# A change to a kernel

A Trainium2 kernel in raw Bass. Each change is traced through the code before it is run; then its result is given, and at the end why.

## The inputs

The reference program's inputs, by name, type and shape:

~~~text
x: float32 [4, 512, 512]
ctx_2048: float32 [4, 1601, 512]
L0_attn_Wi: float32 [512, 512]
L0_attn_Wf: float32 [512, 512]
L0_attn_Wg: float32 [512, 512]
L0_attn_Wo: float32 [512, 512]
L0_attn_gnorm_w: float32 [512]
L0_xattn_Wq: float32 [512, 512]
L0_xattn_Wk: float32 [512, 512]
L0_xattn_Wv: float32 [512, 512]
L0_ffn_w_ln1: float32 [512]
L0_ffn_wq: float32 [512, 512]
L0_ffn_bq: float32 [512]
L0_ffn_wk: float32 [512, 512]
L0_ffn_bk: float32 [512]
L0_ffn_wv: float32 [512, 512]
L0_ffn_bv: float32 [512]
L0_ffn_wo: float32 [512, 512]
L0_ffn_w_ln2: float32 [512]
L0_ffn_w_router: float32 [512, 8]
L0_ffn_w_gate_e: float32 [8, 512, 352]
L0_ffn_w_up_e: float32 [8, 512, 352]
L0_ffn_w_down_e: float32 [8, 352, 512]
L0_ffn_w_sh_gate: float32 [512, 1408]
L0_ffn_w_sh_up: float32 [512, 1408]
L0_ffn_w_sh_down: float32 [1408, 512]
L0_ffn_w_sh_eg: float32 [512, 1]
~~~

## The kernel

This version passes the check below. Parts that the changes do not touch are left out, as marked.

~~~python
import math
from contextlib import ExitStack
import numpy as np
import concourse.bass as bass
from concourse import mybir
F32 = mybir.dt.float32
F32R = mybir.dt.float32r
BF16 = mybir.dt.bfloat16
ALU = mybir.AluOpType
ACT = mybir.ActivationFunctionType
AX_X = mybir.AxisListType.X
P = 128
B, T, H = 4, 512, 512
KC = H // P
TT = T // P
# ... lines 16 to 18 left out
CT = -(-CTX // P)
LAST = CTX - (CT - 1) * P
HH = XH // 2
HG = 4
NG = HH // HG
SPLIT_ROWS = 6 * XD
SH, SD = 16, 32
NEXP, MI, SI = 8, 352, 1408
# ... lines 27 to 32 left out
    def __init__(self, eng, sem, base=0):
        self.eng, self.sem, self.base, self.n = eng, sem, base, 0
# ... lines 35 to 54 left out
    def sem(self, *names):
        got = [self.nc.alloc_semaphore(self.tag + n) for n in names]
        self.sems += got
        return got if len(got) > 1 else got[0]
# ... lines 59 to 69 left out
    def tile(self, name, at, *shape, dt=F32):
        assert at % 8 == 0 and at + math.prod(shape) <= self.columns
        return self.nc.alloc_sbuf_tensor_at(f"{self.name}_{name}", [P, *shape], dt, offset=self.offset + 4 * at)[:]
def identities(nc, ident, ident16):
    with ExitStack() as stack:
# ... lines 75 to 77 left out
        def _(pool):
# ... lines 79 to 83 left out
def product3(pe, out, lhs_hi, lhs_lo, rhs_hi, rhs_lo, chunks, first=True, last=True):
    terms = [(a, b) for c in range(chunks) for a, b in ((lhs_hi, rhs_hi), (lhs_hi, rhs_lo), (lhs_lo, rhs_hi))]
    for i, (a, b) in enumerate(terms):
        c = i // 3
        mm = pe.matmul(out, a(c), b(c), start=first and i == 0, stop=last and i == len(terms) - 1)
    return mm
def keep_busy(pe, dst, ident, times):
    for _ in range(times):
# ... lines 92 to 96 left out
class CrossStart:
    LOADED, SPLIT, MEANS, ROOTS = 4, 2, 3, 2
    def __init__(self, E):
        U = KC * H
# ... lines 101 to 113 left out
    def tile(self, t):
        return one(self.X[:, bass.ds(self.row(t), 1), :])
# ... lines 116 to 139 left out
def hgrn(nc, X, ident, d):
    with ExitStack() as stack:
        m = Memory(nc, stack, "r_")
        U = KC * H
        E = Region(nc, m, "E", 16 * U + 2 * UNIT_BUFS * XH)
# ... lines 145 to 150 left out
        ahead = CrossStart(E)
# ... lines 152 to 169 left out
        _, bank = m.banks()
# ... lines 171 to 197 left out
        def _(sp):
# ... lines 199 to 224 left out
            for n in range(ahead.LOADED):
                sp.dma_start(ahead.c_raw[:, n], d["ctxT"][0, n].rearrange("p (k t) -> p k t", k=KC)).then_inc(s_c[n], 16)
# ... lines 227 to 229 left out
        def _(pool):
# ... lines 231 to 262 left out
            for i in range(ahead.ROOTS):
                pool.wait_ge(s_qms, i + 1)
                pool.tensor_tensor(ahead.rr[:, i], ahead.ms[:, i], half[:], ALU.pow).then_inc(s_qr, 1)
        @block.scalar
        def _(act):
            def split_piece(i, t):
                act.wait_ge(s_piece[i % 2 * KC + t], 32 if i == 2 else 16)
                act.activation(w_hi[i][:, :, t * P:(t + 1) * P], raw_piece(i, t), ACT.Copy).then_inc(s_whi, 1)
            def split_w(i):
                act.wait_ge(s_wo, 16)
                act.activation(w_hi[i][:], w_raw[i % 2][:], ACT.Copy).then_inc(s_whi, 1)
# ... lines 274 to 278 left out
            for k in range(KC):
                act.wait_ge(s_xk[k], 16)
                act.activation(x_hi[:, 1, k], x_raw[:, k], ACT.Copy).then_inc(s_xhi0, 1)
            for i, t in PIECES[1:8]:
                split_piece(i, t)
            def split_x(b):
# ... lines 285 to 287 left out
                act.activation(x_hi[:, (b + 1) % 2], x_raw[:], ACT.Copy).then_inc(s_xhi, 1)
# ... lines 289 to 295 left out
            def high_queries(j):
# ... lines 297 to 299 left out
                act.activation(ahead.wq_hi[:, ks], w_raw[0][:, ks], ACT.Copy).then_inc(s_wqhi, 1)
            for n in range(B * KC):
# ... lines 302 to 317 left out
                if n == 3 * KC:
                    for i in range(TT):
                        act.wait_ge(s_xt, i + 1)
                        act.activation(x_hi[:, 1, :, i * P:(i + 1) * P], ss_bank[:].rearrange("p (k t) -> p k t", k=KC), ACT.Copy).then_inc(s_xthi, 1)
                if n == B * KC - 1:
                    act.wait_ge(s_kv, 16)
                    act.wait_ge(s_gate, GATES * B)
                    act.activation(ahead.w_hi[:, :, 0:H], w_raw[1][:], ACT.Copy).then_inc(s_kvhi, 1)
# ... lines 326 to 328 left out
                act.activation(o_hi[:, t, :], og[:, n % 2, :], ACT.Copy).then_inc(s_ohi, 1)
# ... lines 330 to 332 left out
            for i in range(TT):
                act.wait_ge(s_q, i + 1)
                act.activation(ahead.raw[:, i], query_bank[i], ACT.Copy).then_inc(s_qraw, 1)
                if i == 1:
                    for n in range(ahead.SPLIT):
                        act.wait_ge(s_c[n], 16)
                        act.wait_ge(s_gate, GATES * B)
                        act.activation(ahead.c_hi[:, n], ahead.c_raw[:, n], ACT.Copy).then_inc(s_chi, 1)
        @block.vector
        def _(dve):
            dve.memset(ones[:], 1.0).then_inc(s_const, 1)
            own = Count(dve, s_dve)
            def split_piece(i, t):
                ts = slice(t * P, (t + 1) * P)
                dve.wait_ge(s_whi, split_before(i, t))
                dve.tensor_tensor(w_lo[i][:, :, ts], raw_piece(i, t), w_hi[i][:, :, ts], ALU.subtract).then_inc(s_wlo, 1)
            split_piece(0, 0)
            for k in range(KC):
                dve.wait_ge(s_xhi0, k + 1)
                dve.tensor_tensor(x_lo[:, 1, k], x_raw[:, k], x_hi[:, 1, k], ALU.subtract).then_inc(s_xlo0, 1)
            for i, t in PIECES[1:8]:
                split_piece(i, t)
            def split_w(i):
                dve.wait_ge(s_whi, len(PIECES) + 1)
                dve.tensor_tensor(w_lo[i][:], w_raw[i % 2][:], w_hi[i][:], ALU.subtract).then_inc(s_wlo, 1)
            def split_x(b):
                dve.wait_ge(s_xhi, b)
                dve.tensor_tensor(x_lo[:, (b + 1) % 2], x_raw[:], x_hi[:, (b + 1) % 2], ALU.subtract).then_inc(s_xlo, 1)
            def low_queries(j):
                ks = slice(j * KC // 2, (j + 1) * KC // 2)
                dve.wait_ge(s_wqhi, j + 1)
                dve.tensor_tensor(ahead.wq_lo[:, ks], w_raw[0][:, ks], ahead.wq_hi[:, ks], ALU.subtract).then_inc(s_wqlo, 1)
# ... lines 365 to 386 left out
            def low_part(n):
                dve.wait_ge(s_ohi, n + 1)
                dve.tensor_tensor(o_lo[:, n % KC, :], og[:, n % 2, :], o_hi[:, n % KC, :], ALU.subtract).then_inc(s_olo, 1)
            def mean_square(i):
# ... lines 391 to 395 left out
                dve.tensor_scalar(ahead.ms[:, i], red[:], 1.0 / XD, 1e-6, ALU.mult, ALU.add).then_inc(s_qms, 1)
            def low_weights(ks):
                dve.wait_ge(s_kvhi, 1)
                for k in ks:
                    dve.tensor_tensor(ahead.w_lo[:, k, 0:H], w_raw[1][:, k], ahead.w_hi[:, k, 0:H], ALU.subtract).then_inc(s_kvlo, 1)
            def low_context(n):
                dve.wait_ge(s_chi, n + 1)
                dve.tensor_tensor(ahead.c_lo[:, n], ahead.c_raw[:, n], ahead.c_hi[:, n], ALU.subtract).then_inc(s_clo, 1)
            def residual(b):
# ... lines 405 to 412 left out
                for t in range(TT):
                    dve.wait_ge(s_y, b * TT + t + 1)
                    dve.scalar_tensor_tensor(X[:, b * TT + t], y_bank[t % 2], rr[:, t:t + 1], X[:, b * TT + t], ALU.mult, ALU.add).then_inc(s_z, 1)
                    if b == 2:
                        ts = slice(t * P, (t + 1) * P)
                        dve.wait_ge(s_xthi, t + 1)
                        dve.tensor_tensor(x_lo[:, 1, :, ts], ss_bank[:].rearrange("p (k t) -> p k t", k=KC), x_hi[:, 1, :, ts], ALU.subtract).then_inc(s_xtlo, 1)
# ... lines 420 to 457 left out
        def _(pe):
# ... lines 459 to 482 left out
            def project(b):
# ... lines 484 to 488 left out
                for t in range(TT):
                    last = pe.matmul(ss_bank[:, t:t + 1], sumsq[:, 1, t * P:(t + 1) * P], ones[:], start=t == 0, stop=True, skip_group_check=True)
                last.then_inc(s_ss, 1)
# ... lines 492 to 509 left out
            def query(i):
# ... lines 511 to 519 left out
                product3(pe, query_bank[i], lambda c: x_hi[:, 1, c, ts], lambda c: x_lo[:, 1, c, ts],
                         lambda c: ahead.wq_hi[:, c, :], lambda c: ahead.wq_lo[:, c, :], KC).then_inc(s_q, 1)
# ... lines 522 to 541 left out
class Timeline:
# ... lines 543 to 558 left out
        at = {p.index: p for p in self.items}
# ... lines 560 to 579 left out
    def job_of(self, kind, i):
        if kind == "Q":
            return i // TT * self.JPB + i % TT
        h, lt = divmod(i, CT)
# ... lines 584 to 589 left out
    def unit_of(self, kind, i):
        if kind == "Q":
            return i // TT * self.UPB + i % TT
        h, lt = divmod(i, CT)
# ... lines 594 to 602 left out
    def softmax(self):
# ... lines 604 to 676 left out
        self.ahead = put_at["T", B * self.UPB - 1] + 2
        for h in range(1, 2 * B):
            last = put_at["T", self.unit_of("KV", h * CT + CT - 1)]
# ... lines 680 to 683 left out
def cross_attention(nc, X, regions, first, begun, ident, d):
# ... lines 685 to 689 left out
    CB, PB, RB, VB = 4, 3, 4, 6
# ... lines 691 to 698 left out
    with ExitStack() as stack:
        m = Memory(nc, stack, "c_")
        R, S, A, Q = regions
        sw_hi, sw_lo, h_hi, h_lo, qk_hi, qk_lo = first
# ... lines 703 to 714 left out
        at = PB * HG * T
# ... lines 716 to 758 left out
        s_qb, s_turned, s_sin, s_cos, s_rot, s_qkhi, s_qklo = m.sem("qb", "turned", "sin", "cos", "rot", "qkhi", "qklo")
# ... lines 760 to 768 left out
        def _(sp):
            def store_keys(piece):
                _, h, first, tiles = line.parts(piece.i)
# ... lines 772 to 777 left out
            def store_values(piece):
                n = piece.i
                h, lt = divmod(n, CT)
                sp.wait_ge(s_v, n + 1)
                sp.dma_start(vd[h // 2, :, lt, h % 2 * HH * VW:(h % 2 + 1) * HH * VW], vt[:, v_buf(n)].rearrange("p h e -> p (h e)")).then_inc(s_vst[v_buf(n)], 16)
# ... lines 783 to 786 left out
            def store(piece):
                if piece.kind == "T" and line.parts(piece.i)[0] == "K":
                    store_keys(piece)
                if piece.kind == "KV":
                    h, lt = divmod(piece.i, CT)
# ... lines 792 to 800 left out
            def load_quad(q, first, last, s_done):
# ... lines 802 to 813 left out
                sp.dma_start(vq[:, buf, first:last].rearrange("p l h e -> p l (h e)"), vd[b, :, first:last, g * HG * VW:(g + 1) * HG * VW]).then_inc(s_done, 16)
# ... lines 815 to 817 left out
                for i, x in pairs:
                    rows = kd[b, c, x * XD:(x + 2) * XD, :, first * P:last * P].rearrange("p r n -> (p r) n")
                    for a in range(2):
                        sp.dma_start(kq[a:P:2, buf, i, first * P:last * P].bitcast(F32), rows).then_inc(s_done, 16)
# ... lines 822 to 859 left out
        def _(pool):
# ... lines 861 to 865 left out
            def split(job):
                _, n = line.kind_of(job)
# ... lines 868 to 871 left out
                pool.tensor_tensor(c_lo[:, job % 2], c_raw[:, n % CB], c_hi[:, job % 2], ALU.subtract).then_inc(s_clo, 1)
# ... lines 873 to 882 left out
            for piece in line.items:
# ... lines 884 to 900 left out
                if piece.kind == "A" and piece.i % line.QUARTERS == line.QUARTERS - 1:
# ... lines 902 to 915 left out
                    pool.tensor_tensor(qk_lo[:, step, i], rot[:, i], qk_hi[:, step, i], ALU.subtract).then_inc(s_qklo, 1)
        @block.scalar
        def _(act):
            def high_part(n):
# ... lines 920 to 923 left out
                act.activation(c_hi[:, job % 2], c_raw[:, n % CB], ACT.Copy).then_inc(s_chi, 1)
# ... lines 925 to 927 left out
            for n in range(line.EARLY):
                if n == 4:
                    act.wait_ge(s_w, 16)
                    act.activation(w_hi[:, :, H:2 * H], w_raw[:], ACT.Copy).then_inc(s_whi, 1)
# ... lines 932 to 935 left out
                unit, src = line.unit_of("KV", n), bank_of(piece)
# ... lines 937 to 939 left out
                act.activation(raw[:, unit % RB, n % CT % 2 * HD:n % CT % 2 * HD + HD], src[:, 0:HD], ACT.Copy).then_inc(s_k, 1)
                if v_stored(n):
                    act.wait_ge(s_vst[v_buf(n)], 16 * v_stored(n))
                act.activation(vt[:, v_buf(n), :, 0:XD], src[:, HD:H].rearrange("p (h e) -> p h e", e=XD), ACT.Copy).then_inc(s_v, 1)
# ... lines 944 to 950 left out
        def _(dve):
            own = Count(dve, s_own)
            heads = lambda ap: ap.rearrange("p (h e) -> p h e", e=XD)
            def mean_square(unit):
                w = width(unit)
                n = w // XD
                src = raw[:, unit % RB, 0:w]
# ... lines 958 to 964 left out
            def normalise(unit):
                w = width(unit)
                dve.wait_ge(s_r, unit + 1)
                src = heads(raw[:, unit % RB, 0:w])
                dve.tensor_tensor(src, src, rr[:, unit % RB, 0:w // XD].unsqueeze(2).to_broadcast([P, w // XD, XD]), ALU.mult).then_inc(s_kn, 1)
            def split_low(n):
                job = line.job_of("KV", n)
                dve.wait_ge(s_chi, n + 1)
                dve.tensor_tensor(c_lo[:, job % 2], c_raw[:, n % CB], c_hi[:, job % 2], ALU.subtract).then_inc(s_clo, 1)
            def low_weights(i):
                ks = slice(i * KC // 2, (i + 1) * KC // 2)
                dve.wait_ge(s_whi, 1)
                dve.tensor_tensor(w_lo[:, ks, H:2 * H], w_raw[:, ks], w_hi[:, ks, H:2 * H], ALU.subtract).then_inc(s_wlo, 1)
            def take(piece, early, units):
                i, src = piece.i, bank_of(piece)
                if piece.kind != "KV" or not early:
                    dve.wait_ge(s_put, piece.index + 1)
                if piece.kind == "X":
# ... lines 983 to 988 left out
                    dve.tensor_tensor(c_lo[:, job % 2], chunks, c_hi[:, job % 2], ALU.subtract).then_inc(s_x, 1)
                if piece.kind == "Q" and i >= TT:
                    unit = line.unit_of("Q", i)
                    dve.wait_ge(s_put, turned_before(unit))
                    dve.tensor_copy(raw[:, unit % RB], src[:]).then_inc(s_q, 1)
                    dve.wait_ge(s_q, i + 1)
                if piece.kind == "KV" and not early:
# ... lines 996 to 999 left out
                    dve.tensor_copy(raw[:, unit % RB, at:at + HD], src[:, 0:HD]).then_inc(s_k, 1)
                    if v_stored(i):
                        dve.wait_ge(s_vst[v_buf(i)], 16 * v_stored(i))
                    dve.tensor_copy(vt[:, v_buf(i), :, 0:XD], heads(src[:, HD:H])).then_inc(s_v, 1)
                if piece.kind == "KV" and early and 2 <= i < line.EARLY - 2:
                    split_low(i + 2)
                if piece.kind == "T":
# ... lines 1007 to 1022 left out
                    dve.tensor_tensor(lo, chunks, hi, ALU.subtract).then_inc(s_t, 1)
                if piece.kind == "O":
                    b, g = divmod(i, NQ)
                    turned = src[:].rearrange("p (t g e) -> p t g e", t=TT, g=HG)
# ... lines 1027 to 1034 left out
                if piece.kind == "H":
                    dve.wait_ge(s_small, 32)
                    dve.tensor_scalar(h_hi[:, i, :], src[:], w1[:, i:i + 1], None, ALU.mult).then_inc(s_hhi, 1)
                    dve.wait_ge(s_hhi, i + 1)
                    dve.scalar_tensor_tensor(h_lo[:, i, :], src[:], w1[:, i:i + 1], h_hi[:, i, :], ALU.mult, ALU.subtract).then_inc(s_hlo, 1)
                if piece.kind == "A" and i % line.QUARTERS == line.QUARTERS - 1:
# ... lines 1041 to 1045 left out
                    dve.tensor_scalar(qk[:, i], src[:], bqk[:, i, step:step + 1], None, ALU.add).then_inc(s_qb, 1)
# ... lines 1047 to 1065 left out
            def self_attention_ahead(j):
# ... lines 1067 to 1073 left out
                if 4 <= j < 7:
                    dve.wait_ge(s_shi, j - 3)
                    dve.tensor_tensor(sw_lo[j - 4], staged[j - 4], sw_hi[j - 4], ALU.subtract).then_inc(s_slo, 1)
# ... lines 1077 to 1124 left out
        def _(pe):
# ... lines 1126 to 1136 left out
            def put(piece):
                i, dst = piece.i, bank_of(piece)
# ... lines 1139 to 1218 left out
            for k in range(BLOCKS):
                for u in range(3 * k, min(3 * k + 3, UNITS)):
                    scores(u)
                for t in line.sums[k][0:1 if line.split_pair[k] else 2]:
                    weighted(t)
                if line.fill[k]:
                    put(line.fill[k])
                if line.split_pair[k]:
# ... lines 1227 to 1233 stand in the diff
    w_lo = [R.tile(f"s_lo{i}", (2 * i + 1) * KC * H, KC, H, dt=F32R) for i in range(3)]
    h_hi, h_lo = (S.tile(f"s_h{i}", i * KC * T, KC, T, dt=F32R) for i in range(2))
    qk_hi, qk_lo = (Q.tile(f"s_qk{i}", i * 4 * T, 2, 2, T, dt=F32R) for i in range(2))
    return w_hi, w_lo, h_hi, h_lo, qk_hi, qk_lo
def experts_input(regions):
    R, _, A, _ = regions
    hi = [R.tile(f"g_hi{b}", 2 * b * KC * T, KC, T, dt=F32R) for b in range(B - 1)] + [A.tile("g_hi", 0, KC, T, dt=F32R)]
    lo = [R.tile(f"g_lo{b}", (2 * b + 1) * KC * T, KC, T, dt=F32R) for b in range(B - 1)] + [A.tile("g_lo", KC * T, KC, T, dt=F32R)]
    return hi, lo
def experts_start(regions):
# ... lines 1244 to 1252 stand in the diff
HEADS_AT_ONCE = P // SD
class Steps:
    N = B * KC
    def __init__(self):
        self.items, self.counts, self.spare, self.user = [], {}, 0, {}
# ... lines 1258 to 1291 left out
        self.ahead = [self.item("G", B - 2, k) for k in range(KC)]
        self.last = [self.item("O", B - 1, t) for t in range(TT)]
# ... lines 1294 to 1313 left out
def self_attention(nc, X, regions, first, ahead, hx, slots, ident, ident16, d):
# ... lines 1315 to 1319 left out
    with ExitStack() as stack:
        m = Memory(nc, stack, "s_")
        R, S, A, Q = regions
        w_hi, w_lo, h_hi, h_lo, qk_hi, qk_lo = first
        U = Region(nc, m, "U", 8 * KC * MI)
        up_hi, up_lo = (U.tile(f"s_up{i}", i * 4 * KC * MI, 2, 2, KC, MI, dt=F32R) for i in range(2))
        AREA, FULL = 2 * KC * MI, KC * H
# ... lines 1327 to 1333 stand in the diff
        v = U.tile("s_v", 0, TT, H)
        cos = U.tile("s_cos", FULL, T)
        qk, rot = (U.tile(f"s_rot{i}", 2 * AREA + 2 * i * T, 2, T) for i in range(2))
        turned = [U.tile("s_turned0", 3 * AREA + FULL, T), m.sb("turned1", [P, T])[:]]
        sin, topx = (areas[:, 2 * i:2 * i + 2, AREA - T // 2:AREA] for i in range(2))
# ... lines 1339 to 1353 left out
        at = (2 * HPC + 2 * RING - 1) * T
# ... lines 1355 to 1362 left out
        s_w = m.sem("w")
        s_whi, s_wlo = m.sem("whi", "wlo")
        s_xd, s_uphi, s_uplo = m.sem("xd", "uphi", "uplo")
        s_ss, s_ms, s_r, s_xs, s_put, s_hhi, s_hlo = m.sem("ss", "ms", "r", "xs", "put", "hhi", "hlo")
        s_vs, s_qb, s_tc, s_turned, s_sin, s_rot, s_hi, s_lo = m.sem("vs", "qb", "tc", "turned", "sin", "rot", "hi", "lo")
# ... lines 1368 to 1374 stand in the diff
        block = stack.enter_context(nc.Block())
        @block.sync
        def _(sp):
            sp.dma_start(wo_raw, d["wo"].rearrange("(k p) n -> p k n", p=P)).then_inc(s_w, 16)
            for dst, src in ((bqk[:], d["bqk"]), (sin, d["sin"].rearrange("p (a n) -> p a n", a=2)), (cos, d["cos"]), (w1[:], d["w1"]), (bv[:], d["bv"])):
                sp.dma_start(dst, src).then_inc(s_ld, 16)
# ... lines 1381 to 1383 left out
            for b in range(B):
                if b == 2:
# ... lines 1386 to 1391 left out
                    sp.dma_start(wr, d["wr"].rearrange("(k p) n -> p k n", p=P)).then_inc(s_ahead, 16)
                    sp.dma_start(w2, d["w2"]).then_inc(s_ahead, 16)
                    for j in range(2):
                        rows = d["sup"][j * P:(j + 1) * P].rearrange("p (k n) -> p k n", k=KC)
                        sp.dma_start(up_raw[:, j, :, 0:CHUNKS[0] * P], rows[:, :, 0:CHUNKS[0] * P]).then_inc(s_ahead, 16)
# ... lines 1397 to 1407 left out
        def _(pool):
# ... lines 1409 to 1419 left out
            def rotate(n, i):
# ... lines 1421 to 1427 left out
                pool.tensor_tensor(rot[:, i], rot[:, i], turned[i], ALU.add).then_inc(s_rot, 1)
            pool.wait_ge(s_ld, 80)
            for n in range(2, STEPS):
# ... lines 1431 to 1440 left out
                for i in range(2):
                    pool.wait_ge(s_hi, 2 * (n - 2) + i + 1)
                    pool.tensor_tensor(qk_lo[:, n % 2, i], rot[:, i], qk_hi[:, n % 2, i], ALU.subtract).then_inc(s_lo, 1)
# ... lines 1444 to 1449 left out
        def _(act):
            def squares(kind, b, ts):
                u = line.root(kind, b)
                for t in ts:
# ... lines 1454 to 1461 left out
                    src = X[:, b * TT + t] if kind == "H" else xs[:, t]
                    act.activation(unused, src.rearrange("p (h n) -> p h n", h=HPC), ACT.Square, accum_out=ss[:, t:t + 1]).then_inc(s_ss, 1)
            def normalise(kind, b, ts):
# ... lines 1465 to 1467 left out
                for t in ts:
                    if kind == "H" and b > 2:
                        act.wait_ge(s_hx[t], 16 * (b - 2))
                    src = X[:, b * TT + t] if kind == "H" else xs[:, t]
                    act.activation(xs[:, t], src, ACT.Copy, scale=rr[:, t:t + 1]).then_inc(s_xs, 1)
            def take(item):
                src = bank_of(item)
                if item.kind in "HAVTG":
                    act.wait_ge(s_put, item.index + 1)
                if item.kind == "G":
# ... lines 1478 to 1483 left out
                    act.activation(g_hi[item.n][:, item.i, :], src, ACT.Copy, scale=w2[:, item.i:item.i + 1]).then_inc(s_ghi, 1)
                if item.kind == "H":
                    act.activation(h_hi[:, item.i, :], src, ACT.Copy, scale=w1[:, item.i:item.i + 1]).then_inc(s_hhi, 1)
                if item.kind == "A":
# ... lines 1488 to 1492 left out
                    act.activation(qk[:, item.i], src, ACT.Identity, bias=bqk[:, item.i, c:c + 1]).then_inc(s_qb, 1)
                if item.kind == "V":
                    act.activation(v[:, item.i, :], src, ACT.Copy).then_inc(s_vs, 1)
                if item.kind == "T":
                    if item.n:
                        act.wait_ge(s_st, KC * item.n)
                    act.activation(negm[:], src, ACT.Copy, scale=-1.0).then_inc(s_ng, 1)
# ... lines 1500 to 1507 left out
            act.activation(w_hi[3], wo_raw, ACT.Copy).then_inc(s_whi, 1)
            take(line.values[2])
            take(line.turn[0])
            act.wait_ge(s_ld, 80)
            for n in range(STEPS):
# ... lines 1513 to 1519 stand in the diff
                    if n * TT + kt >= 2:
                        act.wait_ge(s_pv, n * TT + kt - 1)
                    act.activation(pT[:, kt % 2, :, 0:L], psum[:, 0:HPC, 0:L], ACT.Exp, scale=SCALE).then_inc(s_ex, 1)
                    if n == 0 and kt == 0:
                        act.wait_ge(s_wlo, 1)
# ... lines 1525 to 1540 left out
            for t in range(TT):
# ... lines 1542 to 1544 left out
                take(line.ahead[t])
# ... lines 1546 to 1548 left out
            for j in range(2):
                act.activation(up_hi[:, 0, j, :, 0:CHUNKS[0] * P], up_raw[:, j, :, 0:CHUNKS[0] * P], ACT.Copy).then_inc(s_uphi, 1)
# ... lines 1551 to 1555 left out
        def _(dve):
# ... lines 1557 to 1568 left out
            def take(item):
                src, r = bank_of(item), 2 * (item.n - 2) + item.i
                if item.kind == "H":
                    dve.wait_ge(s_hhi, item.nth)
                    dve.scalar_tensor_tensor(h_lo[:, item.i, :], src, w1[:, item.i:item.i + 1], h_hi[:, item.i, :], ALU.mult, ALU.subtract).then_inc(s_hlo, 1)
                if item.kind == "A":
# ... lines 1575 to 1577 left out
                    dve.stream_shuffle(turned[item.i], qk[:, item.i], [(x + SD // 2) % SD for x in range(SD)]).then_inc(s_turned, 1)
                    dve.wait_ge(s_turned, r + 1)
                    swapped = turned[item.i].rearrange("p (a n) -> p a n", a=2)
                    dve.tensor_tensor(swapped, swapped, sin, ALU.mult).then_inc(s_sin, 1)
                if item.kind == "O":
# ... lines 1583 to 1588 left out
                    if item.n == B - 1:
                        dve.wait_ge(s_put, line.ahead[-1].index + 1)
                    if item.n:
                        dve.wait_ge(s_hx[item.i], 16 * item.n)
                    dve.tensor_tensor(xs[:, item.i], X[:, q], src, ALU.add).then_inc(s_x1, 1)
                    dve.wait_ge(s_x1, item.nth)
                    dve.scalar_tensor_tensor(X[:, q], X[:, q], 2.0, src, ALU.mult, ALU.add).then_inc(s_x, 1)
                if item.kind == "G":
                    dve.wait_ge(s_ghi, item.nth)
                    dve.scalar_tensor_tensor(g_lo[item.n][:, item.i, :], src, w2[:, item.i:item.i + 1], g_hi[item.n][:, item.i, :], ALU.mult, ALU.subtract).then_inc(s_glo, 1)
                if item.kind == "R":
                    dve.wait_ge(s_put, item.index + 1)
# ... lines 1601 to 1610 stand in the diff
                    dve.wait_ge(s_put, line.turn[n - 1].index + 1)
                else:
                    dve.wait_ge(s_zero, 1)
                dve.reduce_max(topx[:, t // 2, t % 2, ::SD], psum[:, 0:HPC, 0:(t + 1) * P], AX_X).then_inc(s_top, 1)
            def low_output(n):
                dve.wait_ge(s_ahi, n + 1)
                dve.scalar_tensor_tensor(a_lo[:, n % RING, :], a[:], bv[:, n % KC:n % KC + 1], a_hi[:, n % RING, :], ALU.add, ALU.subtract).then_inc(s_alo, 1)
# ... lines 1618 to 1622 left out
                    selectors()
            dve.wait_ge(s_ld, 80)
            dve.wait_ge(s_whi, 1)
            dve.tensor_tensor(w_lo[3], wo_raw, w_hi[3], ALU.subtract).then_inc(s_wlo, 1)
            for n in range(STEPS):
# ... lines 1628 to 1634 stand in the diff
                        for item in line.early[n][kt]:
                            take(item)
                    if n + 1 < STEPS:
                        maximum(n + 1, TT - 1 - kt)
                    if kt == 0 and n:
# ... lines 1640 to 1662 left out
            def last_low(t):
# ... lines 1664 to 1666 left out
                dve.scalar_tensor_tensor(out, a[:, ts], bv[:, KC - 1:KC], a_hi[:, (STEPS - 1) % RING, ts], ALU.add, ALU.subtract).then_inc(s_alo, 1)
# ... lines 1668 to 1675 left out
            def low_weights(j):
                dve.wait_ge(s_uphi, j + 1)
                dve.tensor_tensor(up_lo[:, 0, j, :, 0:CHUNKS[0] * P], up_raw[:, j, :, 0:CHUNKS[0] * P], up_hi[:, 0, j, :, 0:CHUNKS[0] * P], ALU.subtract).then_inc(s_uplo, 1)
# ... lines 1679 to 1695 left out
        def _(pe):
            rows = [slice(SD * j, SD * j + SD) for j in range(HPC)]
            def put(item, part=None):
                dst = bank_of(item)
# ... lines 1700 to 1705 left out
                ends = {"first": part != 1, "last": part != 0}
                h = (lambda k: h_hi[:, k0 + k, :], lambda k: h_lo[:, k0 + k, :])
                if item.kind == "H":
                    pe.wait_ge(s_xs, line.root("H", n) * TT + TT)
                    for t in range(TT):
                        mm = pe.transpose(dst[:, t * P:(t + 1) * P], xs[:, t, i * P:(i + 1) * P], ident[:])
                if item.kind == "A":
# ... lines 1713 to 1715 left out
                    mm = product3(pe, dst, lambda k: w_hi[i][:, k0 + k, fs], lambda k: w_lo[i][:, k0 + k, fs], *h, chunks, **ends)
                if item.kind == "V":
                    if n:
                        pe.wait_ge(s_hlo, n * KC)
                    mm = product3(pe, dst, lambda k: h_hi[:, k0 + k, ts], lambda k: h_lo[:, k0 + k, ts],
                                  lambda k: w_hi[2][:, k0 + k, :], lambda k: w_lo[2][:, k0 + k, :], chunks, **ends)
                if item.kind == "O":
# ... lines 1723 to 1725 left out
                    mm = product3(pe, dst, lambda k: a_hi[:, at(k), ts], lambda k: a_lo[:, at(k), ts], lambda k: w_hi[3][:, k, :], lambda k: w_lo[3][:, k, :], KC)
                if item.kind == "G":
# ... lines 1728 to 1730 left out
                        pe.wait_ge(s_xs, line.root("O", n) * TT + TT)
                    src = x_in[n] if n < B - 2 else xs
                    for t in range(TT):
                        mm = pe.transpose(dst[:, t * P:(t + 1) * P], src[:, t, i * P:(i + 1) * P], ident[:])
                if item.kind == "R":
# ... lines 1736 to 1747 stand in the diff
                        mm = pe.transpose(dst[:, t * P:(t + 1) * P], topx[:, t // 2, t % 2, :], ident[:])
                if part != 0:
                    mm.then_inc(s_put, 1)
            def maxima(n, t):
                p, L, ts = n % 2, (t + 1) * P, slice(t * P, (t + 1) * P)
# ... lines 1753 to 1840 left out
NTILES = PAIRS + SINGLES
# ... lines 1842 to 1855 left out
class Pass:
    def __init__(self, p, stage, group=None, tile=None):
# ... lines 1858 to 1861 left out
        self.turned = self.subs == 1
        self.inner = [(i * P, P) for i in range(CHUNKS[unit_of(stage)])] if self.shared else IT
        self.chunks = [(0, P)] if self.turned else self.inner
        self.across = MI if self.turned else self.width
# ... lines 1866 to 1875 left out
def moe(nc, X, regions, ahead, begun, hx, slots, ident, d, out):
# ... lines 1877 to 1883 left out
    first = [next(x.p for x in passes if x.stage == w) for w in range(stages)]
# ... lines 1885 to 1887 left out
    turned_before = lambda p: sum(x.turned for x in passes[:p])
    turned_chunks = {base(x.p) for x in passes if x.turned}
    routed = lambda w: unit_of(w) is None
    cols = lambda w: MI if routed(w) else CHUNKS[unit_of(w)] * P
    parts = lambda w: NI if routed(w) else CHUNKS[unit_of(w)]
    ysub = lambda p: sum(x.subs for x in passes[:p])
    xsub = lambda p: sum(x.subs for x in passes[:p] if x.shared)
    esub = lambda p: sum(x.subs for x in passes[:p] if not x.shared)
    yslots = nc.dram_tensor("yslots", (SLOTS, H), F32).ap()
# ... lines 1897 to 1903 stand in the diff
        a_hi, a_lo = (A.tile(f"m_a{i}", at_a + i * 2 * NI * T, 2, NI, T, dt=F32R) for i in range(2))
        at_a += 4 * NI * T
        dn_hi = A.tile("m_dn_hi", at_a, NI, H, dt=F32R)
        spare = A.tile("m_spare", at_a + NI * H, H)
        ring = [dn_raw[:, NI - 1], spare]
        RINGS = len(ring)
        U = Region(nc, m, "U", 8 * KC * MI)
# ... lines 1911 to 1916 left out
        before = m.sb("before", [P, NEXP, NEXP])
        ranks_f = m.sb("ranks_f", [P, 2 * NEXP])
        above = act_f.bitcast(BF16).rearrange("p (t i j) -> p t i j", t=NTILE, i=NEXP)
        equal_f = S.tile("m_equal", at_s, NTILE * NEXP * NEXP // 2)
# ... lines 1921 to 1931 left out
        upto, place = (S.tile(f"m_place{i}", at_s + i * NEXP * NTILE, NEXP * NTILE) for i in range(2))
        at_s += 2 * NEXP * NTILE
        slot_f, chosen = (S.tile(f"m_slot{i}", at_s + i * 2 * NTILE, 2, NTILE) for i in range(2))
        at_s += 4 * NTILE
        mv, ve = S.tile("m_mv", at_s, TT, 2), S.tile("m_ve", at_s + 2 * TT, TT)
        at_s = 2 * KC * T - 2 * NEXP * NTILE
        restart = S.tile("m_restart", at_s, NEXP * NTILE)
        rank = S.tile("m_rank", at_s + NEXP * NTILE, NTILE, NEXP)
# ... lines 1940 to 1955 left out
        _, bank = m.banks()
# ... lines 1957 to 1967 left out
        s_turned = m.sem("turned")
# ... lines 1969 to 1972 left out
        s_shift, s_last, s_scaled = m.sem("shift", "last", "scaled")
# ... lines 1974 to 1977 left out
        def _(sp):
            def load_half(w, j):
# ... lines 1980 to 1983 left out
                sp.dma_start(up_raw[:, j, :, 0:cols(w)], rows[:, :, 0:cols(w)]).then_inc(s_up[j], 16)
# ... lines 1985 to 2038 left out
        def _(pool):
# ... lines 2040 to 2102 left out
        def _(act):
            def split_up(w, j):
# ... lines 2105 to 2108 left out
                if w >= 2:
                    act.wait_ge(s_gu, 2 * base(first[w - 1]))
                act.activation(up_hi[:, w % 2, j, :, 0:cols(w)], up_raw[:, j, :, 0:cols(w)], ACT.Copy).then_inc(s_uphi[j], 1)
            def split_down(w):
# ... lines 2113 to 2116 left out
                if w:
                    act.wait_ge(s_y, ysub(first[w]))
                act.activation(dn_hi[:, 0:parts(w)], dn_raw[:, 0:parts(w)], ACT.Copy).then_inc(s_dnhi, 1)
            def high_rows(tile):
# ... lines 2121 to 2127 left out
                for k in range(KC):
                    act.wait_ge(s_tt, 2 * tile + k // 2 + 1)
                    act.activation(t_hi[tile % 2][:, k, 0:width], t_bank[k // 2][:, (k % 2) * TW:(k % 2) * TW + width], ACT.Copy,
                                   scale=w2[:, k:k + 1]).then_inc(s_thi, 1)
# ... lines 2132 to 2135 left out
            act.activation(shared_w[:].unsqueeze(2), logit[:, :, NEXP:NEXP + 1], ACT.Sigmoid).then_inc(s_sg, 1)
            split_down(0)
            for x in passes:
# ... lines 2139 to 2147 left out
                def high_act(i):
# ... lines 2149 to 2152 left out
                    act.activation(a_hi[0:rows, p % 2, i, 0:width], act_f[0:rows, 0:width], ACT.Copy).then_inc(s_ahi, 1)
                def high_turned():
                    act.wait_ge(s_turned, turned_before(p) + 1)
                    act.wait_ge(s_y, ysub(p - 1))
                    act.activation(a_hi[:, p % 2, :, 0:P], gu_bank[base(p) % 2][0][:, 0:NI * P].rearrange("p (i n) -> p i n", i=NI), ACT.Copy).then_inc(s_ahi, 1)
                def results():
                    for s in range(prev.subs):
# ... lines 2160 to 2163 left out
                        act.activation(ys[:, n % NY], y_bank[s], ACT.Copy).then_inc(s_ye, 1)
# ... lines 2165 to 2211 left out
        def _(dve):
            def split_up(w, j):
                dve.wait_ge(s_uphi[j], w + 1)
                dve.tensor_tensor(up_lo[:, w % 2, j, :, 0:cols(w)], up_raw[:, j, :, 0:cols(w)], up_hi[:, w % 2, j, :, 0:cols(w)], ALU.subtract).then_inc(s_uplo[j], 1)
            def split_down(w):
                dve.wait_ge(s_dnhi, w + 1)
                dve.tensor_tensor(dn_lo[:, 0:parts(w)], dn_raw[:, 0:parts(w)], dn_hi[:, 0:parts(w)], ALU.subtract).then_inc(s_dnlo, 1)
# ... lines 2219 to 2233 left out
            def low_act(x, i):
                n, rows, width = base(x.p) + i, x.chunks[i][1], x.width
                dve.wait_ge(s_ahi, n + 1)
                dve.tensor_tensor(a_lo[0:rows, x.p % 2, i, 0:width], act_f[0:rows, 0:width], a_hi[0:rows, x.p % 2, i, 0:width], ALU.subtract).then_inc(s_alo, 1)
            def low_turned(x):
                n = base(x.p)
                dve.wait_ge(s_ahi, n + 1)
                dve.tensor_tensor(a_lo[:, x.p % 2, :, 0:P], gu_bank[n % 2][0][:, 0:NI * P].rearrange("p (i n) -> p i n", i=NI),
                                  a_hi[:, x.p % 2, :, 0:P], ALU.subtract).then_inc(s_alo, 1)
# ... lines 2243 to 2245 left out
            dve.tensor_tensor(prob[:], logit[:, :, 0:NEXP], small[:].unsqueeze(2).to_broadcast([P, NTILE, NEXP]), ALU.subtract).then_inc(s_mid, 1)
# ... lines 2247 to 2290 left out
            def places():
                each = lambda ap: ap.unsqueeze(2).to_broadcast([P, NEXP, NTILE])
                per_tile = lambda ap: ap.unsqueeze(1).to_broadcast([P, NTILES, NEXP])
                halves = count_f[:].unsqueeze(2).to_broadcast([P, NTILES, NEXP])
# ... lines 2295 to 2361 left out
            def low_rows(tile):
                width = passes[R0 + tile].width
                for k in range(KC):
                    dve.wait_ge(s_thi, KC * tile + k // 2 * 2 + 2)
                    dve.scalar_tensor_tensor(t_lo[tile % 2][:, k, 0:width], t_bank[k // 2][:, (k % 2) * TW:(k % 2) * TW + width], w2[:, k:k + 1],
                                             t_hi[tile % 2][:, k, 0:width], ALU.mult, ALU.subtract).then_inc(s_tlo, 1)
# ... lines 2368 to 2448 left out
        def _(pe):
# ... lines 2450 to 2544 left out
def program(nc, d, out, stop_after=9):
    with ExitStack() as stack:
# ... lines 2547 to 2549 left out
        X = m.sb("X", [P, B * TT, H])
        ident = m.sb("ident", [P, P])
# ... lines 2552 to 2554 left out
        regions = [Region(nc, m, name, n * KC * H) for name, n in (("R", 6), ("S", 2), ("A", 6), ("Q", 2))]
        first = first_step(regions)
        ahead = experts_input(regions), experts_start(regions)
        if stop_after > 1:
            cross_attention(nc, X, regions, first, begun, ident, d)
        if stop_after > 2:
            hx = nc.dram_tensor("hx", (B * T, H), F32).ap()
            slots = nc.dram_tensor("slots", (SLOTS, H), F32).ap()
            weights = self_attention(nc, X, regions, first, ahead, hx, slots, ident, ident16, d)
        if stop_after > 3:
            moe(nc, X, regions, ahead, weights, hx, slots, ident, d, out)
# ... lines 2566 to 2569 left out
        def _(sp):
            sp.dma_start(out.rearrange("b (t p) n -> p (b t) n", p=P), X[:]).then_inc(s_out, 16)
            sp.wait_ge(s_out, 16)
def lay_out(i):
    c = np.ascontiguousarray
    a = {}
    x = np.asarray(i["x"]).reshape(B * T, H)
    a["x"] = x
    a["xT"] = c(x.T)
    for n in ("Wi", "Wf", "Wg"):
        a[f"L0_attn_{n}"] = c(np.asarray(i[f"L0_attn_{n}"]).reshape(KC, P, KC, P).transpose(0, 3, 2, 1).reshape(KC, P, KC * P))
    a["L0_attn_Wo"] = c(np.asarray(i["L0_attn_Wo"]).T)
    a["WqT"] = c(np.asarray(i["L0_xattn_Wq"]).T)
    wkv = np.concatenate([np.asarray(i["L0_xattn_Wk"]), np.asarray(i["L0_xattn_Wv"])], 0).reshape(XH * XD, 2, H)
    a["WkvT"] = c(wkv.transpose(2, 1, 0).reshape(H, 2, 2, HH * XD).transpose(0, 2, 1, 3).reshape(H, 2 * XH * XD))
    ctx = np.asarray(i["ctx_2048"])
    ctx = np.concatenate([ctx, np.zeros((B, CT * P - CTX, H), ctx.dtype)], 1)
    a["ctxT"] = c(ctx.reshape(B, CT, P, KC, P).transpose(0, 1, 4, 3, 2).reshape(B, CT, P, KC * P))
    a["gnorm"] = c(np.asarray(i["L0_attn_gnorm_w"]).reshape(KC, P).T)
    ffn = {k[7:]: np.asarray(v) for k, v in i.items() if k.startswith("L0_ffn_")}
    for n in ("wq", "wk", "wv", "wo"):
        a[n] = ffn[n]
    a["w1"] = c(ffn["w_ln1"].reshape(KC, P).T)
    a["w2"] = c(ffn["w_ln2"].reshape(KC, P).T)
# ... lines 2594 to 2600 stand in the diff
            piece = np.take(w, range(at * P, (at + n) * P), 1 if across else 0)
            gap = [(0, 0), (0, SW - n * P)] if across else [(0, SW - n * P), (0, 0)]
            out.append(np.pad(piece, gap))
            at += n
        return np.stack(out)
    layers = lambda g, u, n, width: c(np.stack([g, u], 1).reshape(n, 2, KC, P, width).transpose(0, 1, 3, 2, 4).reshape(n * 2 * P, KC * width))
    a["up"] = layers(ffn["w_gate_e"], ffn["w_up_e"], NEXP, MI)
    a["sup"] = layers(units(ffn["w_sh_gate"], True), units(ffn["w_sh_up"], True), len(CHUNKS), SW)
    down = np.concatenate([ffn["w_down_e"], np.zeros((NEXP, len(IT) * P - MI, H), np.float32)], 1)
    a["dn"] = c(down.reshape(NEXP, len(IT), P, H).transpose(0, 2, 1, 3).reshape(NEXP * P, len(IT) * H))
    a["sdn"] = c(units(ffn["w_sh_down"], False).reshape(len(CHUNKS), SW // P, P, H).transpose(0, 2, 1, 3).reshape(len(CHUNKS) * P, SW // P * H))
    return a
def rotary():
    f = np.float32
    inv = f(1) / np.power(f(1000000.0), np.arange(0, SD, 2, dtype=f) / f(SD))
    angle = np.arange(T, dtype=f)[None, :] * inv[:, None]
    cos, sin = np.cos(angle), np.sin(angle)
    return (np.tile(np.concatenate([cos, cos], 0), (P // SD, 1)).astype(f),
            np.tile(np.concatenate([-sin, sin], 0), (P // SD, 1)).astype(f))
# ... lines 2620 to 2629 left out
~~~

## The check

Each version is built for the chip and then run in the instruction-level simulator with its race detector on. The run must end, and the outputs must be finite and agree with the reference within bounds. A version can fail by a data race, a semaphore race, a deadlock, NaN or inf, wrong values, a read of memory that it has not written, or a refusal by the build. The simulator fills memory that was never written with NaN and refuses most reads of bytes that still belong to an earlier tile.

## Change 1, to the kernel above

~~~diff
--- before.py
+++ after.py
@@ -1227,7 +1227,7 @@
                     weighted(line.sums[k][1])
             pe.wait_ge(s_ex, UNITS)
             keep_busy(pe, bank[0], ident, 10)
-WR, LG = 72, 16
+LOW, WR = 64, 80
 def first_step(regions):
     R, S, _, Q = regions
     w_hi = [R.tile(f"s_hi{i}", 2 * i * KC * H, KC, H, dt=F32R) for i in range(3)]
@@ -1244,9 +1244,9 @@
     S = regions[1]
     at = 2 * KC * MI
     wr = S.tile("wr", at, KC, WR)
-    wr_hi, wr_lo = (S.tile(f"wr{i}", at + i * KC * WR, KC, WR, dt=F32R) for i in (1, 2))
-    at += 3 * KC * WR
-    return S.tile("up_raw", 0, 2, KC, MI), wr, wr_hi, wr_lo, S.tile("logit", at, B * TT, NEXP + 1), S.tile("w2", at + B * TT * (NEXP + 1), KC)
+    wr_both = S.tile("wr_both", at + KC * WR, KC, WR, dt=F32R)
+    at += 2 * KC * WR
+    return S.tile("up_raw", 0, 2, KC, MI), wr, wr_both, S.tile("logit", at, B * TT, NEXP + 1), S.tile("w2", at + B * TT * (NEXP + 1), KC)
 class Item:
     def __init__(self, kind, n, i, index, nth, bank, old):
         self.kind, self.n, self.i, self.index, self.nth, self.bank, self.old = kind, n, i, index, nth, bank, old
@@ -1327,7 +1327,7 @@
         areas = U.tile("s_areas", 0, 4, AREA)
         w_hi, w_lo = w_hi + [U.tile("s_w_hi3", AREA, KC, H, dt=F32R)], w_lo + [U.tile("s_w_lo3", 3 * AREA, KC, H, dt=F32R)]
         x_in = [R.tile(f"s_in{i}", i * KC * H, TT, H) for i in (4, 5)]
-        (g_hi, g_lo), (up_raw, wr, wr_hi, wr_lo, logit, w2) = ahead
+        (g_hi, g_lo), (up_raw, wr, wr_both, logit, w2) = ahead
         w1 = m.sb("w1", [P, KC])
         bqk = m.sb("bqk", [P, 2, KC])
         bv = m.sb("bv", [P, KC])
@@ -1368,7 +1368,7 @@
         s_max, s_top, s_ng, s_st, s_ex, s_pv = m.sem("max", "top", "ng", "st", "ex", "pv")
         s_rec, s_a, s_ahi, s_alo, s_x1, s_x = m.sem("rec", "a", "ahi", "alo", "x1", "x")
         s_in, s_ahead, s_wrhi, s_wr = m.sem("in0", "in1"), m.sem("ahead"), m.sem("wrhi"), m.sem("wr")
-        s_ghi, s_glo, s_lt, s_lc = m.sem("ghi", "glo", "lt", "lc")
+        s_ghi, s_glo, s_lt, s_low, s_lc = m.sem("ghi", "glo", "lt", "low", "lc")
         s_ve, s_rstd, s_norm = m.sem("ve", "rstd", "norm")
         emptied = {"H": s_hlo, "A": s_qb, "V": s_vs, "O": s_x, "T": s_ng, "G": s_glo, "R": s_lt, "L": s_lc}
         m.clear_passed()
@@ -1513,7 +1513,7 @@
                 b, c = divmod(n, KC)
                 if n == STEPS - 2:
                     act.wait_ge(s_ahead, 64)
-                    act.activation(wr_hi, wr, ACT.Copy).then_inc(s_wrhi, 1)
+                    act.activation(wr_both, wr, ACT.Copy).then_inc(s_wrhi, 1)
                 for kt in range(TT):
                     L = T - kt * P
                     act.wait_ge(s_st, n * KC + kt + 1)
@@ -1601,10 +1601,13 @@
                     dve.wait_ge(s_rot, 2 * (STEPS - 2))
                     if item.n >= 2:
                         dve.wait_ge(s_put, line.find("L", item.n - 2, 0).index + 1)
-                    dve.tensor_copy(turned[item.n % 2][0:LG, :], src[0:LG, :]).then_inc(s_lt, 1)
+                    dve.tensor_copy(turned[item.n % 2][0:WR, :], src[0:WR, :]).then_inc(s_lt, 1)
                 if item.kind == "L":
                     dve.wait_ge(s_put, item.index + 1)
-                    dve.tensor_copy(logit[:, item.n * TT:(item.n + 1) * TT, :], src[:, 0:TT * LG].rearrange("p (t n) -> p t n", t=TT)[:, :, 0:NEXP + 1]).then_inc(s_lc, 1)
+                    halves, to = src[:, 0:TT * WR].rearrange("p (t n) -> p t n", t=TT), logit[:, item.n * TT:(item.n + 1) * TT, :]
+                    dve.tensor_copy(to, halves[:, :, LOW:LOW + NEXP + 1]).then_inc(s_low, 1)
+                    dve.wait_ge(s_low, item.n + 1)
+                    dve.tensor_tensor(to, halves[:, :, 0:NEXP + 1], to, ALU.add).then_inc(s_lc, 1)
             def maximum(n, t):
                 dve.wait_ge(s_max, n * TT + TT - t)
                 if n:
@@ -1628,7 +1631,7 @@
                 b, c = divmod(n, KC)
                 if n == STEPS - 2:
                     dve.wait_ge(s_wrhi, 1)
-                    dve.tensor_tensor(wr_lo, wr, wr_hi, ALU.subtract).then_inc(s_wr, 1)
+                    dve.tensor_tensor(wr_both[:, :, LOW:WR], wr[:, :, LOW:WR], wr_both[:, :, LOW:WR], ALU.subtract).then_inc(s_wr, 1)
                 for kt in range(TT):
                     outputs = c == 1 and kt == TT - 1
                     if outputs:
@@ -1736,12 +1739,12 @@
                     pe.wait_ge(s_wr, 1)
                     for k in range(KC):
                         pe.wait_ge(s_glo, n * KC + k + 1)
-                        mm = product3(pe, dst[0:WR, :], lambda _: wr_hi[:, k, :], lambda _: wr_lo[:, k, :],
-                                      lambda _: g_hi[n][:, k, :], lambda _: g_lo[n][:, k, :], 1, first=k == 0, last=k == KC - 1)
+                        pe.matmul(dst[0:WR, :], wr_both[:, k, :], g_hi[n][:, k, :], start=k == 0, stop=False)
+                        mm = pe.matmul(dst[0:WR, :], wr_both[:, k, :], g_lo[n][:, k, :], start=False, stop=k == KC - 1)
                 if item.kind == "L":
                     pe.wait_ge(s_lt, n + 1)
                     for t in range(TT):
-                        mm = pe.transpose(dst[:, t * LG:(t + 1) * LG], turned[n % 2][0:LG, t * P:(t + 1) * P], ident[0:LG, 0:LG])
+                        mm = pe.transpose(dst[:, t * WR:(t + 1) * WR], turned[n % 2][0:WR, t * P:(t + 1) * P], ident[0:WR, 0:WR])
                 if item.kind == "T":
                     pe.wait_ge(s_top, (n + 1) * TT)
                     for t in range(TT):
@@ -1897,7 +1900,7 @@
     with ExitStack() as stack:
         m = Memory(nc, stack, "m_")
         R, S, A, Q = regions
-        (h_hi, h_lo), (up_raw, _, _, _, logit, w2) = ahead
+        (h_hi, h_lo), (up_raw, _, _, logit, w2) = ahead
         dn_raw, dn_lo = Q.tile("m_dn_raw", 0, NI, H), Q.tile("m_dn_lo", NI * H, NI, H, dt=F32R)
         work = Q.tile("m_work", 2 * NI * H, 2, T)
         at_s, at_a = 2 * KC * MI, 2 * KC * T
@@ -2594,7 +2597,9 @@
     a["bqk"] = c(np.stack([ffn["bq"].reshape(KC, P).T, ffn["bk"].reshape(KC, P).T], 1))
     a["bv"] = c(ffn["bv"].reshape(KC, P).T)
     a["cos"], a["sin"] = rotary()
-    a["wr"] = np.concatenate([ffn["w_router"], ffn["w_sh_eg"], np.zeros((H, 72 - NEXP - 1), np.float32)], 1)
+    a["wr"] = np.zeros((H, WR), np.float32)
+    for at in (0, LOW):
+        a["wr"][:, at:at + NEXP + 1] = np.concatenate([ffn["w_router"], ffn["w_sh_eg"]], 1)
     def units(w, across):
         at, out = 0, []
         for n in CHUNKS:
~~~

### Trace

1. Hunks in order.
 - Constants: `WR, LG = 72, 16` becomes `LOW, WR = 64, 80`.
 - `experts_start`: `wr_hi` and `wr_lo` become `wr_both`, the advance drops to `2 * KC * WR`, and `logit` and `w2` in region S move.
 - `self_attention` unpacks five fewer-named parts plus `w2`, and adds semaphore `s_low`.
 - ACT copies `wr` into `wr_both`. DVE R copies 80 rows. DVE L does a copy, a wait and an add.
 - DVE makes the low half in place in columns 64 to 79.
 - PE R issues two matmuls per k, and PE L transposes with 80 rows.
 - `moe` unpacks the new tuple. `lay_out` writes the router twice.

2. Host array and DMA. `a["wr"]` is [512, 80], with the nine columns at 0..8 and at 64..72 and zeros elsewhere. The load `d["wr"].rearrange("(k p) n -> p k n", p=P)` gives [128, 4, 80], the shape of `wr`. Every column is written, so no unwritten bytes reach `wr_both`. The DRAM declaration is not printed.

3. Splitting the router. ACT writes all 80 columns rounded to F32R and increments `s_wrhi`. DVE waits `s_wrhi` >= 1, then computes `wr - wr_both` into columns 64..79 over its own second operand. Input and output patterns are identical and there is one element per step, so no element is read after its overwrite. Both SBUF inputs start at partition 0, which avoids the different-quadrant hazard in the Trainium skill's VectorE page. `tensor_tensor` has no two-port mode there, so the split-half order does not arise. PE waits `s_wr` >= 1, which follows both writers. Columns 0..8 hold the high part and 64..72 the low part.

4. PE R. For k=0 the first matmul has `start=True`, and the second has `start=False`. k=1 and k=2 accumulate, and k=3 ends with `stop=True` on the `g_lo` matmul. Output is `dst[0:80, :]`, 512 fp32 columns, one bank. `mm` is the last matmul, so `s_put` comes after everything. Rows 0..8 become hi*(g_hi+g_lo) and rows 64..72 become lo*(g_hi+g_lo). Their sum has all three old terms plus lo*lo. Numerically sound. The wait on `s_glo` also covers `g_hi`, since DVE reads `g_hi` to make `g_lo`.

5. R copy and L transpose. `turned[n % 2]` is [128, 512], and rows 0..79 are copied from 80 written PSUM rows. Could the wider rows meet rotation still in flight? DVE waits `s_rot` at `2 * (STEPS - 2)`, which covers all rotations on all partitions, and the reuse at n>=2 waits for L of n-2. Transposes write [128, 80] at t*80: t=0 at 0, t=1 at 80, t=3 at 240..319, inside one 512-column bank. `ident[0:80, 0:80]` matches the 80 input partitions. Legal.

6. L evacuation. `halves` is [128, 4, 80]. The copy takes columns 64..72 and `to` is [128, 4, 9]. `s_low` rises by one per L item. For n=0 the wait is 1 and for n=3 it is 4, which closes the same-engine read-after-write provided L items are taken in order of n. The add has one PSUM input and one SBUF input, so it keeps the PSUM page's limit of one PSUM tensor. `s_lc` fires only on the add, so the bank is released after the last read.

7. Region S addresses, in fp32 columns of 4096. Start: 2*KC*MI = 2*4*352 = 2816.
 - Before: wr parts 3*4*72 = 864, so `logit` was at 3680..3823 (16*9 = 144) and `w2` at 3824..3827.
 - After: `wr` 2816..3135, `wr_both` 3136..3455, `logit` 3456..3599, `w2` 3600..3603.
 All starts are multiples of 8 and inside the region. In `self_attention` these bytes lie in `h_lo` (2048..4095) in both layouts. The waits before the load are left out. `wr` starts at the same column as before, and `w2` stays in the same k=3 chunk (3584..4095).

8. `moe` also lays tiles in S, starting from `at_s` = 2816, and needs `logit` and `w2` alive. Do its tiles stay below 3456? Printed sizes:
 - `equal_f`: 16*8*8/2 = 512.
 - `upto`, `place`: 2*128 = 256.
 - `slot_f`, `chosen`: 2*32 = 64.
 - `mv`, `ve`: 8 + 4 = 12.
 Placed one after another they total 844 columns. The old room was 864; the new room is 640.

9. The advance of `at_s` after `equal_f` stands in left-out lines, so consecutive placement is not proved. One printed line bears on it: `at_s = 2 * KC * T - 2 * NEXP * NTILE` jumps to 3840 for `restart` and `rank`, past the old end of `w2` at 3828. Those two need 256 columns. A jump over `logit` is needed only when the low part uses more than 608 of 864, and 844 fits that. Without an advance the low part would use 512 from printed tiles, and no jump would be needed.

10. Consequence with the advance of 512: `upto` 3328..3455, `place` 3456..3583, `slot_f` 3584..3615, `chosen` 3616..3647, `mv` 3648..3655. `place` lands on `logit` and `slot_f` lands on `w2` (3600..3603). `logit` is read early, for `prob` and the sigmoid. But `w2` is read late: `scale=w2[:, k:k + 1]` in `high_rows` and `w2[:, k:k + 1]` in `low_rows`, for the routed tiles. Those rows are placed by slot, hence after the slots are computed. They would be scaled by slot numbers instead of norm weights: finite and wrong.

11. Would a race be met instead? The late `w2` reads depend on rows dispatched by the slots, so they are ordered after the overwrite. The ACT sigmoid read of `logit` against a DVE write of `place` is less clear; the sigmoid precedes `split_down(0)` on ACT, and DVE waits `s_dnhi` for it, but the position of `places()` is not printed. A race there is possible and ranks second. The `Region.tile` assertion tests only alignment and the region's end, so the overlap does not stop the build on the printed lines.

12. Weighing. The arithmetic, the legality and the semaphores of the new router path close. The layout does not: shrinking the router area by 224 columns pulls `logit` and `w2` down into space that `moe` appears to fill up to 844 of 864. The missing advance leaves some chance of a pass. The forecast is that `w2` is overwritten before the routed tiles use it, giving finite wrong outputs, with a race on `logit` as the lesser possibility.

Verdict before the run: it gives wrong values (chance of passing: 30 in 100).

### Result

The version read memory that it had not written, or went out of bounds.

~~~text
RuntimeError: Attempt to read data for sbuf tensor S_w2_2041 (id: 79) accessed memory that's potentially conflicting with
  - S_m_slot0_21116 (line 72, 
~~~

## Trying a fix

Step 10 found this: the message's `S_w2_2041` (id 79) is `w2` at 3600..3603, and `S_m_slot0_21116` (line 72, then cut) is `slot_f`, likely at 3584..3615. The repair must restore the 864-column advance, leaving `logit` and `w2` above the low tiles and below `restart`.

~~~diff
--- before.py
+++ after.py
@@ -1246,5 +1246,5 @@
     wr = S.tile("wr", at, KC, WR)
     wr_both = S.tile("wr_both", at + KC * WR, KC, WR, dt=F32R)
-    at += 2 * KC * WR
+    at += 3 * KC * 72
     return S.tile("up_raw", 0, 2, KC, MI), wr, wr_both, S.tile("logit", at, B * TT, NEXP + 1), S.tile("w2", at + B * TT * (NEXP + 1), KC)
 class Item:
~~~

The advance is 864 columns again, so `logit` is at 3680..3823 and `w2` at 3824..3827, below `restart` at 3840. The printed low tiles of `moe` end at 3659, and `wr_both` ends at 3455. Both parts regain addresses that worked before the change, so no new space is used. The main remaining risk is a value or ordering error, in parts left out, that the stopped run had not yet met. Chance of passing: 91 in 100.

The patched version passed the check.

The run confirms that restoring the 864-column advance cures the fault; the patched version was not run on a chip. It gives up the 224 columns of region S that the change had freed, and leaves the new router path whole. The literal 72 no longer follows `WR`. The forecast's "end at 3659" is stated as fact, but it rests on the left-out advance after `equal_f`. No other printed place needs mending.

## Why change 1 failed

The deciding rule is the check's stated refusal of a read of bytes that still belong to an earlier tile: `slot_f` had been written over the bytes that are then read as `w2`. Before the change, the larger router area had kept `logit` and `w2` above the low tiles of `moe`. The repair removes the overlap and does not merely silence the check. A chip would likely be harmed: the routed rows depend on the slots, so slot numbers would scale them instead of norm weights (not run).

The trace in hindsight. Steps 7 to 10 reached the real overlap, down to "`slot_f` lands on `w2`". The wrong turn is in steps 10 to 12. "Finite and wrong" was assumed to be how the fault shows, without testing it against the stated check, which stops the late read of `w2` before any output is compared. Step 11 weighed a race and the `Region.tile` assertion at build time, but not the simulator's refusal of the read.

Step 1 miscounts the tuple: it has five names in all, `up_raw, wr, wr_both, logit, w2`, not five plus `w2`. The race on `logit` that step 11 ranks second, from `place` over `logit`, is not in the printed message. That message is cut and the run stopped there. The patched version likely does not have that overlap: by the sum of step 10 `place` ends at 3583, and `logit` begins at 3680.

To carry over. When a change resizes or moves an area inside a region with hand-set offsets, recompute where the tiles behind it land and compare them with later phases' tiles in that region. Where another tile is written over a tile that is still to be read, forecast the checker's refusal of the read before wrong values, if the read is one of the most reads that it refuses.
